# A change to a kernel

A Trainium2 kernel in raw Bass. Each change is traced through the code before it is run; then its result is given, and at the end why.

## The inputs

From the reference program:

~~~python
kernel_name = 'mk_metaformer_d2_conv_nhwc512_r4_d45907'
~~~

The reference program's inputs, by name, type and shape:

~~~text
x: float32 [8, 24, 24, 128]
L0_conv_wq_w: float32 [16, 128]
L0_conv_wq_b: float32 [16]
L0_conv_wk_w: float32 [16, 128]
L0_conv_wk_b: float32 [16]
L0_conv_wv_w: float32 [16, 128]
L0_conv_wv_b: float32 [16]
L0_conv_out_w: float32 [128, 16]
L0_conv_out_b: float32 [128]
L0_conv_w_bias_table: float32 [24, 24]
L0_ffn_router: float32 [128, 8]
L0_ffn_shared_gate: float32 [128, 64]
L0_ffn_shared_up: float32 [128, 64]
L0_ffn_shared_down: float32 [64, 128]
L0_ffn_W_gate: float32 [8, 128, 64]
L0_ffn_W_up: float32 [8, 128, 64]
L0_ffn_W_down: float32 [8, 64, 128]
L1_conv_Wq: float32 [128, 16]
L1_conv_Wk: float32 [128, 16]
L1_conv_Wv: float32 [128, 128]
L1_conv_gamma: float32 [1]
L1_ffn_switch_w: float32 [16, 128]
L1_ffn_switch_b: float32 [16]
L1_ffn_expert_w: float32 [16, 128, 128]
L1_ffn_expert_b: float32 [16, 128]
~~~

## The kernel

This version passes the check below. Parts that the changes do not touch are left out, as marked.

~~~python
from contextlib import ExitStack
import concourse.bass as bass
from concourse import mybir
F32 = mybir.dt.float32
F32R = mybir.dt.float32r
BF16 = mybir.dt.bfloat16
I32 = mybir.dt.int32
ALU = mybir.AluOpType
ACT = mybir.ActivationFunctionType
AX = mybir.AxisListType
B, S, C = 8, 24, 128
SS = S * S
N = B * SS
P = 128
NT = N // P
HID = 16
# ... lines 17 to 20 left out
E1 = 16
CAP = int(1.2 * N / E1)
SR = P
SLOTS = E1 * 3 * SR
GT = 9
CH = 3 * P
HALF = SS // 2
NB_SS = -(-SS // P)
EPS_C, EPS_T = 1e-6, 1e-5
K_ID, K_TRI, K_ONE, K_DIAG, K_SEL, K_SGN, K_PRI, K_EB = 0, 128, 256, 384, 480, 992, 994, 1026
# ... lines 31 to 35 left out
    def did(self, ins):
        ins.then_inc(self.sem, 1)
        self.n += 1
    def wait(self):
        self.eng.wait_ge(self.sem, self.base + self.n)
# ... lines 41 to 46 left out
def metaformer_kernel(nc, A, out):
    ctx = ExitStack()
    with ctx:
        def sb(name, shape, dt=F32):
            return ctx.enter_context(nc.sbuf_tensor(name, shape, dt))
# ... lines 52 to 57 left out
        def late_sem(name):
            return ctx.enter_context(nc.semaphore(name))
        def late_sems(name, n=2):
            return [late_sem(f"{name}{j}") for j in range(n)]
        R = sb("R", [P, NT, C])
        konst = sb("konst", [P, K_COLS])
        ident = konst[:, K_ID:K_ID + P]
        xn = [sb(f"xn{p}", [P, GT, C]) for p in range(2)]
        NG = NT // GT
# ... lines 67 to 70 left out
        xTf = [sb(f"xTf{p}", [P, CH]) for p in range(2)]
        wide0 = sb("wide0", [P, 2 * NB_SS * NB_SS * P])
# ... lines 73 to 75 left out
        psum = [ctx.enter_context(nc.psum_tensor(f"ps{j}", [P, 1024], F32)) for j in range(4)]
        bank = [psum[j // 2][:, (j % 2) * 512:(j % 2) * 512 + 512] for j in range(8)]
        slots = nc.dram_tensor("slots", [2 * SLOTS + N, C], F32, kind="Internal").ap()
        def norm_stats(d, src, n, p, rows, eps, var_ok, mean=0.5):
            for t in range(n):
                ins = nc.vector.bn_stats(st[p][:rows, t, :], src[:, t, :])
            norm_moments(d, ins, n, p, rows, eps, var_ok, mean)
        def norm_moments(d, ins, n, p, rows, eps, var_ok, mean=0.5):
# ... lines 84 to 96 left out
            nc.vector.tensor_scalar(m[:rows, 5, :n], m[:rows, 3, :n], 1.0 / C, eps,
                                    ALU.mult, ALU.add).then_inc(var_ok, 1)
# ... lines 99 to 102 left out
        def norm_apply(src, n, p, rows, xn_ok):
            for t in range(n):
                ins = nc.vector.tensor_scalar(xn[p][:rows, t, :], src[:, t, :], sm[p][:rows, 4, t:t + 1],
                                              rstd[p][:rows, t:t + 1], ALU.subtract, ALU.mult)
            ins.then_inc(xn_ok, 1)
        wkvq = sb("wkvq", [C, 3 * HID])
        bkvq = sb("bkvq", [G96, T96 * 3 * HID])
        wo = sb("wo", [33, C])
        tabT = sb("tabT", [G96, S])
        Wmix = sb("Wmix", [G96, G96])
        wcol = 2 * NB2 * P - P
        wstage = sb("wstage", [C, wcol + 2 * C])
        gu_w = [sb(f"gu_w{h}", [C, wcol + 2 * C], F32R) for h in range(2)]
        wd = sb("wd", [P, NB2, C])
        sel = sb("sel", [P, E2 // 2 * P], F32R)
        rt2 = sb("rt2", [C, E2])
        rt1 = sb("rt1", [C, E1])
        rb1 = sb("rb1", [P, E1])
# ... lines 121 to 126 stand in the diff
        local = ExitStack()
        ctx.callback(local.close)
        def lsb(name, shape, dt=F32):
            return local.enter_context(nc.sbuf_tensor(name, shape, dt))
        kvq = lsb("kvq", [G96, B, T96, 3 * HID])
        stage1 = ExitStack()
        ctx.callback(stage1.close)
        xall = stage1.enter_context(nc.sbuf_tensor("xall", [G96, B * T96, C], F32))
        nmr_odd = stage1.enter_context(nc.sbuf_tensor("nmr_odd", [G96, T96], F32))
        xaT = [wide0[:, p * SS:(p + 1) * SS] for p in range(2)]
        def image(i, p):
            return bass.ds(T96 * (2 * i + p), T96)
        xa_in, xn_ok, xaT_ps, xaT_ok = sems("xa_in"), sems("xn_ok"), sems("xaT_ps"), sems("xaT_ok")
# ... lines 140 to 146 stand in the diff
                for b in range(B):
                    if b >= 2:
                        sp.wait_ge(xa_in[b % 2], 16 * (b // 2))
                    sp.dma_start(xall[:, T96 * b:T96 * (b + 1), :],
                                 A["x"][b].rearrange("(t r) w c -> (r w) t c", r=4)).then_inc(xa_in[b % 2], 16)
                    if b == 1:
                        sp.dma_start(ident, A["konst"][:, K_ID:K_ID + P]).then_inc(ld, 16)
                        sp.dma_start(wkvq[:], A["wkvq"]).then_inc(ld, 16)
                        sp.dma_start(bkvq[:], A["bkvq"].to_broadcast([G96, T96 * 3 * HID])).then_inc(ld, 16)
                sp.dma_start(konst[:, K_ID + P:], A["konst"][:, K_ID + P:]).then_inc(ld2, 16)
                sp.dma_start(R[:], A["x"].rearrange("b h w c -> (b h w) c").rearrange(
                    "(t p) c -> p t c", p=P)).then_inc(ld2, 16)
                for k in range(4):
                    sp.dma_start(tabT[k * S:(k + 1) * S, :], A["tabT"]).then_inc(ld2, 16)
                sp.wait_ge(wo0, 1)
                sp.dma_start(wo[0:HID, :], A["woT"]).then_inc(ld2, 16)
                sp.dma_start(wo[32:33, :], A["ob"].rearrange("(o c) -> o c", o=1)).then_inc(ld2, 16)
                sp.dma_start(wstage[:], A["wstage"]).then_inc(ld2, 16)
                sp.dma_start(wd[:, 0:NB2 - 1, :], A["wd"].rearrange("(k p) c -> p k c", p=P)).then_inc(ld2, 16)
                sp.dma_start(wd[0:H2, NB2 - 1, :], A["wd_s"]).then_inc(ld2, 16)
                sp.dma_start(rt2[:], A["rt2"]).then_inc(ld2, 16)
                sp.dma_start(rt1[:], A["rt1"]).then_inc(ld2, 16)
                sp.dma_start(rb1[:], A["rb1"].rearrange("(o e) -> o e", o=1).to_broadcast([P, E1])).then_inc(ld2, 16)
# ... lines 170 to 175 stand in the diff
                nc.gpsimd.memset(wo[:], 0.0).then_inc(wo0, 1)
                nc.gpsimd.memset(neg_half[:], -0.5).then_inc(msk, 1)
                pool.wait_ge(msk, 1)
                with pool.Fori(0, B // 2) as i:
                    for p in range(2):
                        pool.wait_ge(var_ok[p], i + 1)
                        norm_rstd(T96, p, G96, rstd_ok[p])
                    pool.wait_ge(rstd_ok[1], 2 * i + 1)
                    nc.gpsimd.tensor_tensor(nmr_odd[:], sm[1][:G96, 4, :T96], rstd[1][:G96, :T96],
                                            ALU.mult).then_inc(rstd_ok[1], 1)
            @block.vector
            def _(dve):
                d = Steps(dve, dve1)
                def add_bias(i):
                    dve.wait_ge(ld, 16 * LOADS1)
                    for p in range(2):
                        dve.wait_ge(kvq_ps[p], i + 1)
                        nc.vector.tensor_tensor(kvq[:, 2 * i + p],
                                                bank[4 + p][:G96, :T96 * 3 * HID].rearrange("p (t d) -> p t d", t=T96),
                                                bkvq[:].rearrange("p (t d) -> p t d", t=T96),
                                                ALU.add).then_inc(kvq_ok[p], 1)
# ... lines 197 to 214 left out
            def _(pe):
                def trip(i, first=False):
                    for p in range(2):
# ... lines 218 to 220 left out
                        for t in range(T96):
                            last = nc.tensor.transpose(
# ... lines 223 to 225 left out
                    for p in range(2):
# ... lines 227 to 230 left out
                        for t in range(T96):
                            last = nc.tensor.matmul(o[:G96, t * 3 * HID:(t + 1) * 3 * HID],
# ... lines 233 to 240 left out
            def _(act):
                def trip(i, first=False):
                    act.wait_ge(rstd_ok[1], 2 * i + 2)
                    if not first:
                        act.wait_ge(xaT_ps[1], i)
                    for t in range(T96):
                        ins = nc.scalar.activation(xn[1][:G96, t, :], xall[:, image(i, 1), :][:, t, :], ACT.Identity,
                                                   bias=nmr_odd[:, t:t + 1], scale=rstd[1][:G96, t:t + 1])
                    ins.then_inc(xn_ok[1], 1)
                    for p in range(2):
                        act.wait_ge(xaT_ps[p], i + 1)
                        if not first:
                            act.wait_ge(kvq_ps[p], i)
                        nc.scalar.activation(xaT[p].rearrange("c (h n) -> c h n", h=2),
                                             psum[p][:].rearrange("c (h n) -> c h n", h=2)[:, :, :HALF],
                                             ACT.Copy).then_inc(xaT_ok[p], 1)
                trip(0, first=True)
                with act.Fori(1, B // 2) as i:
                    trip(i)
        stage1.close()
        TD = T96 * HID
# ... lines 262 to 271 left out
        TOK = (6, 7, 0, 1)
# ... lines 273 to 324 left out
            def _(act):
                nc.scalar.activation(tabT[:], tabT[:], ACT.Exp).then_inc(tab, 1)
                nc.scalar.activation(btd(eq), kv4[:, :, :, 2, :], ACT.Exp, scale=-1.0).then_inc(eqs, 1)
                act.wait_ge(ksub, 1)
                nc.scalar.activation(ek[:], ek[:], ACT.Exp).then_inc(eks, 1)
                for h in range(2):
                    act.wait_ge(mix_ps, h + 1)
                    nc.scalar.activation(mt[:, 2 * h], bank[3 * h + 2][:TD, :CH], ACT.Copy).then_inc(qTs, 1)
                nc.scalar.activation(gu_w[0][:], wstage[:], ACT.Copy).then_inc(split_h, 1)
                for g in range(2):
                    act.wait_ge(nm3, g + 1)
                    for t in range(GT):
                        ins = nc.scalar.activation(xn[g][:, t, :], R[:, GT * g + t, :], ACT.Identity,
                                                   bias=nmr3[g][:, t:t + 1], scale=rstd[g][:, t:t + 1])
                        if t % 3 == 2:
                            ins.then_inc(xn3[g], 1)
            @block.gpsimd
            def _(pool):
                nc.gpsimd.memset(ytok[:], 1.0).then_inc(ones2, 1)
                for g in range(NG):
                    pool.wait_ge(var3, g + 1)
                    norm_rstd(GT, g, P, rs3)
                    if g < 2:
                        pool.wait_ge(rs3, g + 1)
                        nc.gpsimd.tensor_tensor(nmr3[g][:], sm[g][:, 4, :], rstd[g][:], ALU.mult).then_inc(nm3, 1)
            @block.sync
            def _(sp):
                sp.wait_ge(ones2, 1)
                for h in range(2):
                    sp.wait_ge(y_ok, h + 1)
                    for t in range(T96):
                        to = ytok[0:HID, :].rearrange("d (b t n) -> d b t n", b=B, t=T96)
                        sp.dma_start(to[:, 4 * h:4 * h + 4, t, :],
                                     y[h][t * HID:(t + 1) * HID, :].rearrange("d (b n) -> d b n", b=4)
                                     ).then_inc(y_in[h], 16)
# ... lines 360 to 386 left out
        V = [sb(f"V{p}", [P, NB_SS, C + 1]) for p in range(2)]
        Q = [sb(f"Q{p}", [97, NB_SS * P], F32R) for p in range(3)]
        K = [sb(f"K{p}", [97, NB_SS * P], F32R) for p in range(3)]
# ... lines 390 to 395 left out
        local = ExitStack()
# ... lines 397 to 403 left out
        CB = [0, 1, 4, 5, 6, 7]
        TB = 4
# ... lines 406 to 449 left out
            def _(pool):
                nc.gpsimd.memset(wd[H2:P, NB2 - 1, :], 0.0).then_inc(wz3, 1)
                pool.wait_ge(wz3, 1)
                nc.gpsimd.memset(cT[:].bitcast(F32), 0.0).then_inc(cz3, 1)
# ... lines 454 to 490 left out
            def _(act):
                for i in range(TRIPS3):
                    for u in range(6):
                        q, n = u % 2, 3 * i + u // 2
                        act.wait_ge(tr3, 6 * i + u + 1)
                        if n:
                            act.wait_ge(lm3[q], n)
                        nc.scalar.activation(xTf[q][:], bank[CB[u]][:, :CH], ACT.Copy)
                        nc.scalar.activation(xTH[:, slice(CH * (6 * i + u), CH * (6 * i + u + 1))], bank[CB[u]][:, :CH],
                                             ACT.Copy).then_inc(xt3, 1)
                act.wait_ge(sl3, 1)
                nc.scalar.activation(ex8[0], d8[0], ACT.Exp).then_inc(ex3, 1)
                nc.scalar.activation(sel[:], konst[:, K_SEL:K_SEL + E2 * H2], ACT.Copy)
# ... lines 504 to 529 left out
            def _(dve):
                d = Steps(dve, dve3b)
                d.n = TOP2_STEPS
                choose(d, 1)
                weigh(d, 1)
                for b in range(NT // TB):
                    dve.wait_ge(cH3, b + 1)
                    at = slice(b * TB * P, (b + 1) * TB * P)
                    nc.vector.tensor_tensor(cT[32:32 + E2, at], bank[b % 8][:E2, :], cT[0:E2, at].bitcast(F32),
                                            ALU.subtract).then_inc(cL3, 1)
            @block.scalar
            def _(act):
                def high_weights(first, end):
                    for b in range(first, end):
                        act.wait_ge(cps3, b + 1)
                        nc.scalar.activation(cT[0:E2, b * TB * P:(b + 1) * TB * P], bank[b % 8][:E2, :],
                                             ACT.Copy).then_inc(cH3, 1)
                act.wait_ge(cz3, 1)
                high_weights(0, EARLY)
                act.wait_ge(sl3, 2)
                nc.scalar.activation(ex8[1], d8[1], ACT.Exp).then_inc(ex3, 1)
                high_weights(EARLY, NT // TB)
            @block.tensor
            def _(pe):
                for b in range(NT // TB):
                    if b == EARLY:
                        pe.wait_ge(spl3, 2)
                    if b >= 8:
                        pe.wait_ge(cL3, b - 7)
                    for t in range(TB):
                        last = nc.tensor.transpose(bank[b % 8][:E2, t * P:(t + 1) * P], weights[:, b * TB + t, :], ident)
                    last.then_inc(cps3, 1)
# ... lines 562 to 578 left out
        with nc.Block() as block:
            @block.gpsimd
            def _(pool):
                nc.gpsimd.memset(zrow[:], 0.0).then_inc(z4, 1)
                z = Steps(pool, k0)
                firsts = [(K[q][:], 0.0) for q in range(3)] + [(Q[q][64:97, :], 0.0) for q in range(3)]
                firsts += [(Q[q][r:r + 1, :], -1.0) for q in range(3) for r in (64, 96)]
                firsts += [(Q[q][:, SS:], 0.0) for q in range(3)]
                firsts += [(V[p][64:P, NB_SS - 1, :C], 0.0) for p in range(2)]
                firsts += [(V[p][:, :, C:C + 1], 1.0) for p in range(2)] + [(carry[:], 0.0)]
                firsts += [(mx[p][:], 0.0) for p in range(2)] + [(nomax[:], 0.0)]
                firsts += [(pt_tiles[p][64:P, NB_SS - 1, :], 0.0) for p in range(2)]
                firsts += [(pt_tiles[0][:, :, SS:], 0.0), (pt_tiles[1][:, :, :P - SS % P], 0.0)]
                for ap, value in firsts:
                    z.did(nc.gpsimd.memset(ap.bitcast(F32), value))
                    z.wait()
                for g in range(BEFORE):
                    pool.wait_ge(var5, g + 1)
                    norm_rstd(GT, g, P, rs5)
            @block.sync
            def _(sp):
                sp.wait_ge(z4, 1)
                for k in range(SLOTS // (SR * 12)):
                    sp.dma_start(slots[k * SR * 12:(k + 1) * SR * 12, :].rearrange("(p t) c -> p t c", t=12),
                                 zrow[:SR]).then_inc(zf4, 16)
                for k in range(NT // 12):
                    first = SLOTS + k * P * 12
                    sp.dma_start(slots[first:first + P * 12, :].rearrange("(p t) c -> p t c", t=12),
                                 zrow[:]).then_inc(zf4, 16)
                sp.wait_ge(zf4, 16 * ZFILLS)
# ... lines 609 to 694 left out
            def _(dve):
# ... lines 696 to 725 left out
                def ahead(u):
                    if u < 6:
                        g = u // 3
                        for t in range(3 * (u % 3), 3 * (u % 3) + 3):
                            ins = nc.vector.bn_stats(st[g][:, t, :], R[:, GT * g + t, :])
                        if u % 3 == 2:
                            norm_moments(f, ins, GT, g, P, EPS_C, var5)
                    elif u < 9:
                        if u == 6:
                            dve.wait_ge(rs5, 1)
                        for t in range(3 * (u - 6), 3 * (u - 6) + 3):
                            ins = nc.vector.tensor_scalar(xn[0][:, t, :], R[:, t, :], sm[0][:, 4, t:t + 1],
# ... lines 738 to 749 left out
        GN = GT * P
        JB = [(k * P, min(P, SS - k * P)) for k in range(NB_SS)]
        PT = pt_tiles
        PT_AT = [0, P - SS % P]
# ... lines 754 to 756 left out
        gidx = sb("gidx", [P, NT], I32)
        prob = sb("prob", [P, NT])
        local = ExitStack()
# ... lines 760 to 766 left out
        oh = [lsb(f"oh{p}", [P, GT, E1], BF16) for p in range(2)]
        lg = [lsb(f"lg{p}", [P, GT, E1]) for p in range(2)]
        lx = [lsb(f"lx{p}", [P, GT, E1]) for p in range(2)]
        w1 = [lsb(f"w1_{p}", [P, GT, E1]) for p in range(2)]
        cm = [lsb(f"cm{p}", [P, 8, GT]) for p in range(2)]
        sidx = [lsb(f"sidx{p}", [P, GT], I32) for p in range(2)]
        var6, rs6, xn6, t_ps, t_hi, t_lo, qk_ps, sh_ok, st_ok, qk_in = (
            late_sem(n) for n in "var6 rs6 xn6 t_ps t_hi t_lo qk_ps sh_ok st_ok qk_in".split())
        qk_in = [qk_in, late_sem("qk_in1")]
        no_max = late_sem("no_max")
        v_ps, v_ok, e_ps, mx_ok, mT, mH, mL, et_ps, pt_ok, pv, o_ok, k6 = (
            late_sem(n) for n in "v_ps v_ok e_ps mx_ok mT mH mL et_ps pt_ok pv o_ok k6".split())
        l_tr, l_xt, l_ps, lg_ok, d6, ex6, oh6, cnt6, cr6, sx6, rr5, r6 = (
# ... lines 780 to 785 stand in the diff
            g, odd = n // 2, n % 2
            if not odd:
                return [(k * P, m, GT * g + k, 0) for k, (_, m) in enumerate(JB)]
            return [(0, P // 2, GT * g + NB_SS - 1, P // 2)] + [
                ((k + 1) * P, P, GT * g + NB_SS + k, 0) for k in range(NB_SS - 1)]
        def tiles(g):
            return slice(GT * g, GT * (g + 1))
        def ahead(n):
            g, chunks = ((n + 3) // 2, (0, 1)) if n % 2 else ((n + 2) // 2, (2,))
            return (g, chunks) if 0 <= g < NG else (None, ())
        def behind(n, lag):
            g = (n - lag) // 2
            return g if (n - lag) % 2 == 0 and 0 <= g < NG else None
        def xn_buffer(g):
# ... lines 800 to 805 stand in the diff
            return c.unsqueeze(2).to_broadcast([P, GT, E1])
        with nc.Block() as block:
            @block.gpsimd
            def _(pool):
                for g in range(BEFORE, NG):
# ... lines 811 to 816 left out
                    for t in range(GT):
                        ins = nc.gpsimd.tensor_scalar(xn[p][:, t, :], R[:, GT * g + t, :], sm[p][:, 4, t:t + 1],
                                                      rstd[p][:, t:t + 1], ALU.subtract, ALU.mult)
                    ins.then_inc(xn5, 1)
                def scatter(g, ts):
                    if ts[0] == 0:
                        pool.wait_ge(sx6, g + 1)
                    for t in ts:
                        nc.gpsimd.indirect_dma_start(
                            slots, bass.IndirectOffsetOnAxis(sidx[g % 2][:, t:t + 1], 0),
                            xn_buffer(g)[:, t, :], None).then_inc(sc6[g % 2], 16)
                def rstd6(g):
# ... lines 829 to 834 left out
                    nc.gpsimd.tensor_tensor(nmr[p][:], sm[p][:, 4, :], rstd[p][:], ALU.mult).then_inc(rs6, 1)
                rstd6(0)
                rstd6(1)
                scatter(0, range(GT))
                rstd6(2)
                scatter(1, range(0, SPLIT))
# ... lines 841 to 849 stand in the diff
                    sp.sem_clear(done)
                for n in range(B):
                    q = n % 3
                    sp.wait_ge(st_ok, n + 1)
                    if n >= 3:
                        sp.wait_ge(et_ps, NB_SS * (n - 2))
                    sp.dma_start(Q[q][0:64, :SS].bitcast(F32), sQK[n % 2][0:64, :].bitcast(F32)).then_inc(qk_in[n % 2], 16)
                    sp.dma_start(K[q][0:64, :SS].bitcast(F32), sQK[n % 2][64:128, :].bitcast(F32)).then_inc(
# ... lines 858 to 863 stand in the diff
                o_step = Steps(dve, rr5)
                r = Steps(dve, r6)
                def apply5(g):
                    p = g % 2
                    dve.wait_ge(rs5, g + 1)
                    norm_apply(R[:, tiles(g), :], GT, p, P, xn5)
                def maximum(n, k):
                    m = JB[k][1]
                    dve.wait_ge(e_ps, NB_SS * n + k + 1)
# ... lines 873 to 876 left out
                def stack(n):
# ... lines 878 to 880 left out
                    nc.vector.scalar_tensor_tensor(
                        sQK[n % 2][:].rearrange("r (h n) -> r h n", h=2), halves(psum[2]), konst[:, K_SGN + 1:K_SGN + 2],
                        sH[n % 2][:].bitcast(F32).rearrange("r (h n) -> r h n", h=2),
                        ALU.mult, ALU.subtract).then_inc(st_ok, 1)
# ... lines 885 to 888 left out
                def attended(n, ks):
                    blocks = i_blocks(n)
                    dve.wait_ge(pv, NB_SS * n + ks[-1] + 1)
                    for k in ks:
                        _, m, _, lo = blocks[k]
                        at = k % 3 * (C + 1) + C
# ... lines 895 to 897 left out
                    for k in ks:
                        _, m, tile, lo = blocks[k]
                        o = bank[6 + k // 3][lo:lo + m, k % 3 * (C + 1):k % 3 * (C + 1) + C]
                        at = R[lo:lo + m, tile, :]
                        nc.vector.scalar_tensor_tensor(at, o, rs[n % 2][lo:lo + m, k:k + 1], at,
                                                       ALU.mult, ALU.add).then_inc(o_ok, 1)
                def low_halves(n):
                    g, chunks = ahead(n)
                    for c in chunks:
                        dve.wait_ge(t_hi, 3 * g + c + 1)
                        at = slice(g * GN + c * CH, g * GN + (c + 1) * CH)
# ... lines 909 to 934 left out
                def route_slot(g):
# ... lines 936 to 941 left out
                    r.wait()
                    r.did(nc.vector.tensor_reduce(c[:, 2], w1[p][:], AX.X, ALU.add))
                def place_counts(g):
# ... lines 945 to 950 left out
                    nc.vector.tensor_tensor(carry[:, 1 - p], bank[4][:, GT * E1:(GT + 1) * E1], carry[:, p],
                                            ALU.add).then_inc(cr6, 1)
                def place_sums(g):
                    p = g % 2
                    c = cm[p]
                    r.wait()
                    r.did(nc.vector.tensor_tensor(w1[p][:], lg[p][:], oh[p][:], ALU.mult))
                    dve.wait_ge(ex6, g + 1)
                    r.did(nc.vector.tensor_reduce(c[:, 3], lx[p][:], AX.X, ALU.add))
                    r.wait()
                    r.did(nc.vector.tensor_reduce(c[:, 4], w1[p][:], AX.X, ALU.add))
                    r.did(nc.vector.reciprocal(prob[:, tiles(g)], c[:, 3]))
                def place_index(g):
                    p = g % 2
# ... lines 965 to 970 stand in the diff
                    r.did(nc.vector.tensor_tensor(c[:, 6], c[:, 6], trash, ALU.subtract))
                    r.wait()
                    r.did(nc.vector.tensor_tensor(c[:, 6], c[:, 6], c[:, 5], ALU.mult))
                    r.wait()
                    r.did(nc.vector.tensor_tensor(c[:, 6], c[:, 6], trash, ALU.add))
                    r.wait()
                    if g >= 2:
                        dve.wait_ge(sc6[p], 16 * GT * (g // 2))
                    nc.vector.tensor_copy(sidx[p][:], c[:, 6]).then_inc(sx6, 1)
                    r.did(nc.vector.scalar_tensor_tensor(gidx[:, tiles(g)], c[:, 5], float(SLOTS + N), c[:, 6],
# ... lines 981 to 985 left out
                for n in range(-2, LAST):
                    stats = n + 2 if n in (0, 1) else behind(n, 3)
                    for k in range(NB_SS):
# ... lines 989 to 992 left out
                        if stats is not None and k < 3:
# ... lines 994 to 1001 left out
                            for t in range(3 * k, 3 * k + 3):
                                ins = nc.vector.bn_stats(st[stats % 2][:, t, :], R[:, GT * stats + t, :])
# ... lines 1004 to 1018 left out
                    if 0 <= n + 1 < B:
                        low_row(n + 1)
                    if behind(n, 6) is not None:
                        place_sums(behind(n, 6))
                        place_index(behind(n, 6))
                    if behind(n, 5) is not None:
                        add_bias(behind(n, 5), 2)
                    if n > -2:
# ... lines 1027 to 1032 stand in the diff
                    g, chunks = ahead(n)
                    for c in chunks:
                        act.wait_ge(t_ps, 3 * g + c + 1)
                        nc.scalar.activation(hT[:, g * GN + c * CH:g * GN + (c + 1) * CH], bank[4 + c % 2][:, :CH],
                                             ACT.Copy).then_inc(t_hi, 1)
                def router_copy(g, c):
# ... lines 1039 to 1045 stand in the diff
                        if 0 <= n < B:
                            m = JB[k][1]
                            act.wait_ge(et_ps, NB_SS * n + k + 1)
                            if k == 0 and n >= 2:
                                act.wait_ge(pv, NB_SS * (n - 1))
                            at = slice(PT_AT[n % 2], PT_AT[n % 2] + SS)
                            nc.scalar.activation(PT[n % 2][:m, k, at].rearrange("j (h n) -> j h n", h=2),
                                                 halves(psum[0], m), ACT.Exp).then_inc(pt_ok, 1)
                        if k == 0 and 0 <= n + 2 < B:
# ... lines 1055 to 1057 left out
                            nc.scalar.activation(sH[n % 2][:].rearrange("r (h n) -> r h n", h=2), halves(psum[2]),
                                                 ACT.Copy, scale=konst[:, K_SGN:K_SGN + 1]).then_inc(sh_ok, 1)
# ... lines 1060 to 1066 left out
                        if g is not None and k < 3:
                            if k == 0:
                                act.wait_ge(rs6, 2 * g + 2)
                                if g == NG - 1:
                                    act.wait_ge(pv, NB_SS * (B - 1))
                                elif g >= 2:
                                    act.wait_ge(sc6[g % 2], 16 * GT * (g // 2))
                                else:
                                    act.wait_ge(t_ps, 3 * (g + 3))
                            for t in range(3 * k, 3 * k + 3):
                                ins = nc.scalar.activation(xn_buffer(g)[:, t, :], R[:, GT * g + t, :], ACT.Identity,
                                                           bias=nmr[g % 2][:, t:t + 1], scale=rstd[g % 2][:, t:t + 1])
                            ins.then_inc(xn6, 1)
                        if k == 3 and 0 <= n < B:
                            act.wait_ge(v_ps, n + 1)
                            if n >= 2:
                                act.wait_ge(pv, NB_SS * (n - 1))
                            for kk, (_, m) in enumerate(JB):
                                at = kk // 4 * 512 + kk % 4 * C
                                ins = nc.scalar.activation(V[n % 2][:m, kk, :C], psum[2][:m, at:at + C], ACT.Copy,
                                                           scale=gam[:m])
                            ins.then_inc(v_ok, 1)
                    if 0 <= n + 1 < B:
                        act.wait_ge(mT, n + 2)
                        nc.scalar.activation(K[(n + 1) % 3][64:65, :SS], psum[1][0:1, :SS], ACT.Copy).then_inc(mH, 1)
# ... lines 1092 to 1097 stand in the diff
                def banks_empty():
                    for kind, read in (("T", t_lo), ("QK", st_ok), ("V", v_ok), ("L", lg_ok), ("C", cr6)):
                        if issued[kind]:
                            pe.wait_ge(read, issued[kind])
                def transposes(n):
                    g, chunks = ahead(n)
                    if chunks:
                        pe.wait_ge(xn5, g + 1)
                        banks_empty()
                    for c in chunks:
                        for t in range(3):
                            last = nc.tensor.transpose(bank[4 + c % 2][:, t * P:(t + 1) * P], xn[g % 2][:, 3 * c + t, :],
                                                       ident)
                        last.then_inc(t_ps, 1)
                        issued["T"] += 1
                def project_qk(n):
                    banks_empty()
                    w = slice(W_QK, W_QK + C)
                    for h in range(2):
                        o = psum[2][:, h * 512:h * 512 + HALF]
                        at = slice(n * SS + h * HALF, n * SS + (h + 1) * HALF)
                        nc.tensor.matmul(o, gu_w[0][:, w], hT[:, at], start=True, stop=False)
                        nc.tensor.matmul(o, gu_w[0][:, w], lT[:, at], start=False, stop=False)
                        last = nc.tensor.matmul(o, gu_w[1][:, w], hT[:, at], start=False, stop=True)
                    last.then_inc(qk_ps, 1)
                    issued["QK"] += 1
                def project_v(n):
                    banks_empty()
                    w = slice(W_V, W_V + C)
                    for k, (j0, m) in enumerate(JB):
                        o = psum[2][:m, k // 4 * 512 + k % 4 * C:k // 4 * 512 + k % 4 * C + C]
                        at = slice(n * SS + j0, n * SS + j0 + m)
                        nc.tensor.matmul(o, hT[:, at], gu_w[0][:, w], start=True, stop=False)
                        nc.tensor.matmul(o, lT[:, at], gu_w[0][:, w], start=False, stop=False)
                        last = nc.tensor.matmul(o, hT[:, at], gu_w[1][:, w], start=False, stop=True)
                    last.then_inc(v_ps, 1)
                    issued["V"] += 1
                def energies(n, k):
# ... lines 1136 to 1146 left out
                    for h in range(2):
                        last = nc.tensor.matmul(psum[e_pair(n, k)][:, h * 512:h * 512 + HALF], K[n % 3][:, i0:i0 + P],
                                                Q[n % 3][:, h * HALF:(h + 1) * HALF], start=True, stop=True)
                    last.then_inc(e_ps, 1)
                def energies_T(n, k):
# ... lines 1152 to 1156 left out
                    for h in range(2):
                        last = nc.tensor.matmul(psum[0][:, h * 512:h * 512 + HALF], Q[n % 3][:, j0:j0 + P],
                                                K[n % 3][:, h * HALF:(h + 1) * HALF], start=True, stop=True)
                    last.then_inc(et_ps, 1)
                def maxima_row(n):
                    pe.wait_ge(mx_ok, NB_SS * (n + 1))
                    for k, (i0, _) in enumerate(JB):
                        last = nc.tensor.transpose(psum[1][:, i0:i0 + P], mx[n % 2][:, k:k + P], ident)
                    last.then_inc(mT, 1)
                def attend(n, k):
# ... lines 1167 to 1170 left out
                    if k in (0, 3) and n:
                        pe.wait_ge(o_ok, NB_SS * (n - 1) + (3 if k == 0 else NB_SS))
                    for jk in range(NB_SS):
                        last = nc.tensor.matmul(bank[6 + k // 3][:, k % 3 * (C + 1):(k % 3 + 1) * (C + 1)],
                                                PT[n % 2][:, jk, i0:i0 + P], V[n % 2][:, jk, :],
                                                start=jk == 0, stop=jk == NB_SS - 1)
                    last.then_inc(pv, 1)
                def router_transposes(g, c):
# ... lines 1179 to 1181 left out
                    elif c == 2 and l_bank(g, c) is not bank[0]:
                        banks_empty()
                    elif c == 2 and 2 * g + 5 > B + 2:
                        pe.wait_ge(lg_ok, 3 * g)
                    for t in range(3):
                        last = nc.tensor.transpose(l_bank(g, c)[:, t * P:(t + 1) * P],
                                                   xn_buffer(g)[:, 3 * c + t, :], ident)
                    last.then_inc(l_tr, 1)
                    issued["L"] += 1
                def logits(g, c):
# ... lines 1192 to 1198 stand in the diff
                    pe.wait_ge(k6, 2)
                    pe.wait_ge(oh6, g + 1)
                    o = bank[4]
                    nc.tensor.matmul(o[:, :GT * E1], tri[:], oh[g % 2][:].rearrange("p t e -> p (t e)"),
                                     start=True, stop=False, skip_group_check=True)
                    for t in range(GT):
                        later = GT - t
                        last = nc.tensor.matmul(
                            o[:, (t + 1) * E1:(GT + 1) * E1].rearrange("p (k e) -> p k e", e=E1), ones[:],
                            oh[g % 2][:, t:t + 1, :].to_broadcast([P, later, E1]),
                            start=False, stop=t == GT - 1, skip_group_check=True)
                    last.then_inc(cnt6, 1)
                    issued["C"] += 1
                transposes(-3)
                for n in range(-2, LAST):
                    g = behind(n, 5)
                    for k in range(NB_SS):
# ... lines 1216 to 1229 left out
                        if k == 3 and 0 <= n < B:
                            project_v(n)
                        if k == (4 if n < B else 1) and g is not None:
                            router_transposes(g, 2)
                        if k == 4 and behind(n, 6) is not None:
                            counts(behind(n, 6))
                        if 0 <= n - 1 < B and k == NB_SS - 1:
                            attend(n - 1, k)
                    if 0 <= n + 1 < B:
                        maxima_row(n + 1)
# ... lines 1240 to 1276 stand in the diff
                    if e >= NBANK:
                        pe.wait_ge(ye7, e - NBANK + 1)
                    for t in range(3):
# ... lines 1280 to 1331 stand in the diff
    row = np.arange(P)
    k[:, K_ID:K_ID + P] = np.eye(P)
    k[:, K_TRI:K_TRI + P] = row[:, None] <= row[None, :]
    k[:, K_ONE:K_ONE + P] = 1
    k[:G96, K_DIAG:K_DIAG + G96] = row[:G96, None] // S == row[None, :G96] // S
# ... lines 1337 to 1371 left out
def kernel(**inputs):
# ... lines 1373 to 1377 left out
    A = {n[3:]: nc.dram_tensor(n, a.shape, mybir.dt.from_np(a.dtype), kind="ExternalInput").ap()
# ... lines 1379 to 1383 left out
~~~

## The check

Each version is built for the chip and then run in the instruction-level simulator with its race detector on. The run must end, and the outputs must be finite and agree with the reference within bounds. A version can fail by a data race, a semaphore race, a deadlock, NaN or inf, wrong values, a read of memory that it has not written, or a refusal by the build. The simulator fills memory that was never written with NaN and refuses most reads of bytes that still belong to an earlier tile.

## Change 1, to the kernel above

~~~diff
--- before.py
+++ after.py
@@ -121,6 +121,7 @@
         gam = sb("gam", [P, 1])
         ew = sb("ew", [C, E1, C])
         eb = sb("eb", [P, E1, C])
+        ebr = sb("ebr", [E1, C])
         W_QK, W_V = wcol, wcol + C
         ld = sem("ld")
         ld2 = sem("ld2")
@@ -140,7 +141,7 @@
         var_ok, rstd_ok, kvq_ps, kvq_ok = sems("var_ok"), sems("rstd_ok"), sems("kvq_ps"), sems("kvq_ok")
         dve1, msk = sem("dve1"), sem("msk")
         wo0 = sem("wo0")
-        LOADS1, LOADS2 = 3, 2 + 4 + 11
+        LOADS1, LOADS2 = 3, 2 + 4 + 12
         with nc.Block() as block:
             @block.sync
             def _(sp):
@@ -170,6 +171,7 @@
                 sp.dma_start(gam[:], A["gam"].rearrange("(o e) -> o e", o=1).to_broadcast([P, 1])).then_inc(ld2, 16)
                 sp.dma_start(ew[:], A["ew"]).then_inc(ld2, 16)
                 sp.dma_start(eb[:], A["eb"].rearrange("(o e) c -> o e c", o=1).to_broadcast([P, E1, C])).then_inc(ld2, 16)
+                sp.dma_start(ebr[:], A["eb"]).then_inc(ld2, 16)
                 sp.wait_ge(ld2, 16 * LOADS2)
             @block.gpsimd
             def _(pool):
@@ -780,6 +782,28 @@
             late_sem(n) for n in "l_tr l_xt l_ps lg_ok d6 ex6 oh6 cnt6 cr6 sx6 rr5 r6".split())
         sc6 = late_sems("sc6")
         early.close()
+        NBANK = 4
+        ROUTED = NG - 1
+        DENSE = tuple(range(GT * ROUTED, NT))
+        NXE, NYE = 9, 6
+        xe = [lsb(f"xe{e}", [SR, 3, C]) for e in range(NXE)]
+        fetched = [xn[0][:], xn[1][:], wide0[:, GT * C:2 * GT * C].rearrange("p (t c) -> p t c", c=C)]
+        xeT = [wide0[:, 2 * GT * C + q * CH:2 * GT * C + (q + 1) * CH] for q in range(NBANK)]
+        spare = wide0[:SR, 2 * GT * C + NBANK * CH:]
+        ye = [spare[:, e * CH:(e + 1) * CH].rearrange("p (t c) -> p t c", c=C) for e in range(NYE)]
+        dense_w = lsb("dense_w", [P, GT, E1])
+        drop_w = lsb("drop_w", [P, GT])
+        wT = lsb("wT", [E1, GT * P])
+        xT3 = [xTf[0], xTf[1], lsb("xT3", [P, CH])]
+        in7, st7 = late_sems("in7", E1), late_sem("st7")
+        tr7, xt7, ym7, ye7 = (late_sem(n) for n in "tr7 xt7 ym7 ye7".split())
+        dw9, wt9, wc9, q9, s9, b9 = (late_sem(n) for n in "dw9 wt9 wc9 q9 s9 b9".split())
+        NPART = NT // 3
+        ga8 = late_sems("ga8", ROUTED * 3)
+        r8, d8o, o8 = late_sem("r8"), late_sem("d8o"), late_sem("o8")
+        rows_in = slots[0:SLOTS, :].rearrange("(e p t) c -> e p t c", e=E1, t=3)
+        rows_out = slots[SLOTS + N:, :].rearrange("(e p t) c -> e p t c", e=E1, t=3)
+        out_t = out.rearrange("b h w c -> (b h w) c").rearrange("(t p) c -> p t c", p=P)
         def halves(ap, rows=P):
             return ap[:rows].rearrange("r (h n) -> r h n", h=2)[:, :, :HALF]
         def i_blocks(n):
@@ -800,6 +824,8 @@
             return xn[g % 2] if g < NG - 1 else wide0[:, :GT * C].rearrange("p (t c) -> p t c", c=C)
         def l_bank(g, c):
             return bank[0] if c == 2 and 2 * g + 5 > B else bank[4 + c % 2]
+        def router_in(g, c):
+            return xT3[c] if g == ROUTED else xTf[(3 * g + c) % 2]
         def e_pair(n, k):
             return 1 if n else 1 - k % 2
         def per_expert(c):
@@ -841,9 +867,12 @@
                 rstd6(3)
                 scatter(1, range(SPLIT, GT))
                 scatter(2, range(GT))
-                scatter(3, range(GT))
-                for p in range(2):
-                    pool.wait_ge(sc6[p], 16 * GT * 2)
+                pool.wait_ge(pv, NB_SS * B)
+                pool.wait_ge(st7, 16 * E1)
+                for t in range(GT * ROUTED):
+                    nc.gpsimd.indirect_dma_start(
+                        fetched[t // GT][:, t % GT, :], None, slots,
+                        bass.IndirectOffsetOnAxis(gidx[:, t:t + 1], 0)).then_inc(ga8[t // 3], 16)
             @block.sync
             def _(sp):
                 for done in early_sems:
@@ -858,6 +887,21 @@
                         qk_in[n % 2], 16)
                     if n >= 3:
                         sp.dma_start(K[q][64:97, :SS].bitcast(F32), nomax[:]).then_inc(no_max, 16)
+                sp.wait_ge(sc6[0], 16 * GT * 2)
+                sp.wait_ge(sc6[1], 16 * GT)
+                for e in range(E1):
+                    if e >= NXE:
+                        sp.wait_ge(tr7, e - NXE + 1)
+                    sp.dma_start(xe[e % NXE][:], rows_in[e]).then_inc(in7[e], 16)
+                for part in range(ROUTED * 3):
+                    at = slice(3 * part, 3 * part + 3)
+                    sp.wait_ge(r8, part + 1)
+                    sp.dma_start(out_t[:, at, :], R[:, at, :]).then_inc(o8, 16)
+                for c in range(3):
+                    at = slice(GT * ROUTED + 3 * c, GT * ROUTED + 3 * c + 3)
+                    sp.wait_ge(d8o, c + 1)
+                    sp.dma_start(out_t[:, at, :], R[:, at, :]).then_inc(o8, 16)
+                sp.wait_ge(o8, 16 * NPART)
             @block.vector
             def _(dve):
                 d = Steps(dve, dve5)
@@ -965,6 +1009,13 @@
                     c = cm[p]
                     r.wait()
                     r.did(nc.vector.tensor_scalar(c[:, 5], c[:, 4], float(CAP), None, ALU.is_le))
+                    if g == ROUTED:
+                        r.wait()
+                        r.did(nc.vector.tensor_tensor(c[:, 6], c[:, 5], prob[:, tiles(g)], ALU.mult))
+                        r.wait()
+                        nc.vector.tensor_tensor(dense_w[:], oh[p][:], per_expert(c[:, 6]), ALU.mult).then_inc(dw9, 1)
+                        nc.vector.tensor_tensor(drop_w[:], prob[:, tiles(g)], c[:, 6], ALU.subtract).then_inc(dw9, 1)
+                        return
                     r.did(nc.vector.scalar_tensor_tensor(c[:, 6], c[:, 4], -1.0, c[:, 2], ALU.add, ALU.add))
                     r.wait()
                     trash = konst[:, K_N:K_N + NT][:, tiles(g)]
@@ -1027,6 +1078,44 @@
                         low_halves(n)
                     if 0 <= n - 1 < B:
                         attended(n - 1, (3, 4))
+                for e in range(E1):
+                    dve.wait_ge(ym7, e + 1)
+                    if e >= NYE:
+                        dve.wait_ge(st7, 16 * (e - NYE + 1))
+                    nc.vector.tensor_tensor(ye[e % NYE], bank[NBANK + e % NBANK][:SR, :CH].rearrange("p (t c) -> p t c", c=C),
+                                            eb[:SR, e:e + 1, :].to_broadcast([SR, 3, C]), ALU.add).then_inc(ye7, 1)
+                def combine(part):
+                    dve.wait_ge(ga8[part], 16 * 3)
+                    for t in range(3 * part, 3 * part + 3):
+                        ins = nc.vector.scalar_tensor_tensor(R[:, t, :], fetched[t // GT][:, t % GT, :], prob[:, t:t + 1],
+                                                             R[:, t, :], ALU.mult, ALU.add)
+                    ins.then_inc(r8, 1)
+                count = 0
+                def add_to(t, of, weight):
+                    nonlocal count
+                    if count >= 3:
+                        dve.wait_ge(s9, count - 2)
+                    at = R[:, GT * ROUTED + t, :]
+                    nc.vector.scalar_tensor_tensor(at, of, weight, at, ALU.mult, ALU.add).then_inc(s9, 1)
+                    count += 1
+                dve.wait_ge(dw9, 2)
+                for c in range(3):
+                    for t in range(3 * c, 3 * c + 3):
+                        add_to(t, xn_buffer(ROUTED)[:, t, :], drop_w[:, t:t + 1])
+                    for quad in range(4):
+                        dve.wait_ge(q9, 4 * c + quad + 1)
+                        for e in range(4):
+                            for t in range(3 * c, 3 * c + 3):
+                                add_to(t, bank[3 * (quad % 2) + t % 3][:, e * C:(e + 1) * C],
+                                       dense_w[:, t, 4 * quad + e:4 * quad + e + 1])
+                    dve.wait_ge(b9, c + 1)
+                    dve.wait_ge(s9, count)
+                    at = slice(GT * ROUTED + 3 * c, GT * ROUTED + 3 * c + 3)
+                    nc.vector.tensor_tensor(R[:, at, :], R[:, at, :],
+                                            bank[6 + c % 2][:, :CH].rearrange("p (t c) -> p t c", c=C),
+                                            ALU.add).then_inc(d8o, 1)
+                    for part in range(3 * c, 3 * c + 3):
+                        combine(part)
             @block.scalar
             def _(act):
                 def high_halves(n):
@@ -1039,7 +1128,7 @@
                     act.wait_ge(l_tr, 3 * g + c + 1)
                     if 3 * g + c >= 2:
                         act.wait_ge(l_ps, 3 * g + c - 1)
-                    nc.scalar.activation(xTf[(3 * g + c) % 2][:], l_bank(g, c)[:, :CH], ACT.Copy).then_inc(l_xt, 1)
+                    nc.scalar.activation(router_in(g, c)[:], l_bank(g, c)[:, :CH], ACT.Copy).then_inc(l_xt, 1)
                 for n in range(-3, LAST):
                     g = behind(n, 4)
                     for k in range(NB_SS):
@@ -1092,6 +1181,23 @@
                     if behind(n, 5) is not None:
                         router_copy(behind(n, 5), 2)
                     high_halves(n)
+                def store(e):
+                    act.wait_ge(ye7, e + 1)
+                    act.dma_start(rows_out[e], ye[e % NYE]).then_inc(st7, 16)
+                act.wait_ge(pv, NB_SS * B)
+                for e in range(E1):
+                    q = e % NBANK
+                    act.wait_ge(tr7, e + 1)
+                    if e >= NBANK:
+                        act.wait_ge(ym7, e - NBANK + 1)
+                    nc.scalar.activation(xeT[q], bank[q][:, :3 * SR], ACT.Copy).then_inc(xt7, 1)
+                    if e >= 2:
+                        store(e - 2)
+                for e in range(E1 - 2, E1):
+                    store(e)
+                act.wait_ge(wt9, 1)
+                nc.scalar.activation(wT[:, :8 * P], psum[3][:E1, :], ACT.Copy)
+                nc.scalar.activation(wT[:, 8 * P:], bank[0][:E1, :P], ACT.Copy).then_inc(wc9, 1)
             @block.tensor
             def _(pe):
                 issued = dict(T=0, QK=0, V=0, L=0, C=0)
@@ -1192,7 +1298,7 @@
                     pe.wait_ge(l_xt, 3 * g + c + 1)
                     for t in range(3):
                         last = nc.tensor.matmul(l_bank(g, c)[:, CH + t * E1:CH + (t + 1) * E1],
-                                                xTf[(3 * g + c) % 2][:, t * P:(t + 1) * P], rt1[:], start=True, stop=True)
+                                                router_in(g, c)[:, t * P:(t + 1) * P], rt1[:], start=True, stop=True)
                     last.then_inc(l_ps, 1)
                 def counts(g):
                     banks_empty()
@@ -1240,37 +1346,6 @@
                     if g is not None:
                         logits(g, 2)
                     transposes(n)
-        local.close()
-        local = ExitStack()
-        ctx.callback(local.close)
-        NBANK = 4
-        xe = [lsb(f"xe{e}", [SR, 3, C]) for e in range(E1)]
-        spare = wide0[:SR, 2 * GT * C + NBANK * CH:]
-        ye = [spare[:, e * CH:(e + 1) * CH].rearrange("p (t c) -> p t c", c=C) if e < 6
-              else lsb(f"ye{e}", [SR, 3, C])[:] for e in range(E1)]
-        xeT = [wide0[:, 2 * GT * C + q * CH:2 * GT * C + (q + 1) * CH] for q in range(NBANK)]
-        in7, st7 = late_sems("in7", E1), late_sem("st7")
-        tr7, xt7, ym7, ye7 = (late_sem(n) for n in "tr7 xt7 ym7 ye7".split())
-        NPART = NT // 3
-        ga8 = late_sems("ga8", NPART)
-        r8, o8 = late_sem("r8"), late_sem("o8")
-        rows_in = slots[0:SLOTS, :].rearrange("(e p t) c -> e p t c", e=E1, t=3)
-        rows_out = slots[SLOTS + N:, :].rearrange("(e p t) c -> e p t c", e=E1, t=3)
-        out_t = out.rearrange("b h w c -> (b h w) c").rearrange("(t p) c -> p t c", p=P)
-        fetched = [xn[0][:], xn[1][:]] + [wide0[:, p * GT * C:(p + 1) * GT * C].rearrange("p (t c) -> p t c", c=C)
-                                          for p in range(2)]
-        with nc.Block() as block:
-            @block.sync
-            def _(sp):
-                for e in range(E1):
-                    sp.dma_start(xe[e][:], rows_in[e]).then_inc(in7[e], 16)
-                for part in range(NPART):
-                    at = slice(3 * part, 3 * part + 3)
-                    sp.wait_ge(r8, part + 1)
-                    sp.dma_start(out_t[:, at, :], R[:, at, :]).then_inc(o8, 16)
-                sp.wait_ge(o8, 16 * NPART)
-            @block.tensor
-            def _(pe):
                 def product(e):
                     q = e % NBANK
                     pe.wait_ge(xt7, e + 1)
@@ -1280,52 +1355,45 @@
                         last = nc.tensor.matmul(bank[NBANK + q][:SR, t * C:(t + 1) * C],
                                                 xeT[q][:, t * SR:(t + 1) * SR], ew[:, e, :], start=True, stop=True)
                     last.then_inc(ym7, 1)
+                banks_empty()
+                pe.wait_ge(o_ok, NB_SS * B)
                 for e in range(E1):
                     q = e % NBANK
                     pe.wait_ge(in7[e], 16)
                     if e >= NBANK:
                         pe.wait_ge(xt7, e - NBANK + 1)
                     for t in range(3):
-                        last = nc.tensor.transpose(bank[q][:, t * SR:(t + 1) * SR], xe[e][:, t, :], ident[:SR, :SR])
+                        last = nc.tensor.transpose(bank[q][:, t * SR:(t + 1) * SR], xe[e % NXE][:, t, :], ident[:SR, :SR])
                     last.then_inc(tr7, 1)
                     if e >= 2:
                         product(e - 2)
                 for e in range(E1 - 2, E1):
                     product(e)
-            @block.scalar
-            def _(act):
-                def store(e):
-                    act.wait_ge(ye7, e + 1)
-                    act.dma_start(rows_out[e], ye[e]).then_inc(st7, 16)
-                for e in range(E1):
-                    q = e % NBANK
-                    act.wait_ge(tr7, e + 1)
-                    if e >= NBANK:
-                        act.wait_ge(ym7, e - NBANK + 1)
-                    nc.scalar.activation(xeT[q], bank[q][:, :3 * SR], ACT.Copy).then_inc(xt7, 1)
-                    if e >= 4:
-                        store(e - 4)
-                for e in range(E1 - 4, E1):
-                    store(e)
-            @block.vector
-            def _(dve):
-                for e in range(E1):
-                    dve.wait_ge(ym7, e + 1)
-                    nc.vector.tensor_tensor(ye[e], bank[NBANK + e % NBANK][:SR, :CH].rearrange("p (t c) -> p t c", c=C),
-                                            eb[:SR, e:e + 1, :].to_broadcast([SR, 3, C]), ALU.add).then_inc(ye7, 1)
-                for part in range(NPART):
-                    dve.wait_ge(ga8[part], 16 * 3)
-                    for t in range(3 * part, 3 * part + 3):
-                        ins = nc.vector.scalar_tensor_tensor(R[:, t, :], fetched[t // GT][:, t % GT, :], prob[:, t:t + 1],
-                                                             R[:, t, :], ALU.mult, ALU.add)
-                    ins.then_inc(r8, 1)
-            @block.gpsimd
-            def _(pool):
-                pool.wait_ge(st7, 16 * E1)
-                for t in range(NT):
-                    nc.gpsimd.indirect_dma_start(
-                        fetched[t // GT][:, t % GT, :], None, slots,
-                        bass.IndirectOffsetOnAxis(gidx[:, t:t + 1], 0)).then_inc(ga8[t // 3], 16)
+                pe.wait_ge(dw9, 2)
+                pe.wait_ge(ye7, E1)
+                for t in range(GT):
+                    o = psum[3][:E1, t * P:(t + 1) * P] if t < 8 else bank[0][:E1, :P]
+                    last = nc.tensor.transpose(o, dense_w[:, t, :], ident)
+                last.then_inc(wt9, 1)
+                for c in range(3):
+                    for quad in range(4):
+                        if (c, quad) >= (0, 2):
+                            pe.wait_ge(s9, 51 * ((4 * c + quad - 2) // 4) + 3 + 12 * ((4 * c + quad - 2) % 4 + 1))
+                        elif quad == 0:
+                            pe.wait_ge(wc9, 1)
+                        for t in range(3):
+                            last = nc.tensor.matmul(bank[3 * (quad % 2) + t], xT3[c][:, t * P:(t + 1) * P],
+                                                    ew[:, 4 * quad:4 * quad + 4, :].rearrange("c e f -> c (e f)"),
+                                                    start=True, stop=True)
+                        last.then_inc(q9, 1)
+                    if c >= 2:
+                        pe.wait_ge(d8o, c - 1)
+                    for t in range(3):
+                        last = nc.tensor.matmul(bank[6 + c % 2][:, t * P:(t + 1) * P],
+                                                wT[:, (3 * c + t) * P:(3 * c + t + 1) * P], ebr[:],
+                                                start=True, stop=True)
+                    last.then_inc(b9, 1)
+        local.close()
 def constants():
     import numpy as np
     k = np.zeros((P, K_COLS), np.float32)
~~~

### Trace

1. Hunks in order.
 - `ebr` [16,128] is added, with one more load on `ld2`; `LOADS2` goes from 17 to 18.
 - The stage-7 names move into the attention block: `xe` shrinks to 9 buffers and `ye` to 6. New are `dense_w`, `drop_w`, `wT`, `xT3`, and semaphores `dw9 wt9 wc9 q9 s9 b9 d8o`. `ga8` has 9 members.
 - `router_in` picks the buffer for group 3.
 - Pool drops `scatter(3)`, waits on `pv` and `st7`, then gathers 27 tiles.
 - SP loads `xe` and stores `out`.
 - `place_index(3)` ends in dense weights.
 - DVE gains the expert bias loop, `combine`, `add_to`; ACT gains `xeT` copies, stores and `wT`; PE gains experts and dense products in banks 0 to 7. The block boundary and `local.close()` go.

2. Load count. 2+4+12 = 18, with one `ebr` DMA added, and `ld2` is awaited only at its total. `ebr` is first read in the `b9` matmuls, after that wait. This closes.

3. `wide0` columns. 2·5·5·128 = 6400. Group 3's `xn_buffer` is 0:1152, `fetched[2]` is 1152:2304, `xeT` is 2304:3840, and six `ye` of 384 fill 3840:6144. No overlap among them. PT lived there: ACT and Pool wait for `pv` ≥ 5·8 = 40, and DVE writes `ye` only after `ym7`, which PE raises after its last `attend`. Those matmuls complete in program order according to the Trainium skill's TensorE page. Closed.

4. Router staging. `router_in(3,0)` is `xTf[0]`, while item 8, (2,2), also used `xTf[0]`. ACT waits `l_ps` ≥ 3·3+0-1 = 8, which covers items 0 to 7 only. Can copy 9 overwrite item 8's operand? ACT also waits `l_tr` ≥ 10. PE issues `logits(2,2)` at the end of n=9, with `g = behind(n, 5)`, and group 3's transposes only when `behind(n, 5)` is 3, at n=11. PE completion order puts item 8 before that increment. Copy 10 to `xTf[1]` needs `l_ps` ≥ 9, past item 7. `xT3[2]` is fresh. The buffer change holds.

5. Dense weights. `prob` is written with `r.did`, and `place_index` opens with `r.wait()`. `c[:,6]` = keep·prob, then another wait. `dense_w` and `drop_w` = prob - keep·prob raise `dw9` to 2; DVE and PE both wait for 2. The value becomes R + drop·x + the sum over e of w·(x·ew) + w·eb, as required. Skipping `sidx`/`gidx` for group 3 is matched by no scatter and no gather for it.

6. Scatter completion. SP waits `sc6[0]` ≥ 16·9·2 = 288 (groups 0 and 2) and `sc6[1]` ≥ 144 (group 1). These are full totals, so every row has landed before `rows_in` is read. Pool's later gather follows through `in7`, PE, ACT, DVE and `st7`. Closed.

7. `xe` reuse. For e=9 SP waits `tr7` ≥ 1, for e=15 `tr7` ≥ 7: the transpose of e-9 is done. Every e has its own `in7[e]`, awaited at 16. No count is shared here.

8. PSUM entry. `banks_empty()` covers T, QK, V, L and C; `o_ok` ≥ 40 frees banks 6 and 7. After the experts, `ye7` ≥ 16 frees banks 4 to 7 and the last products' `xt7` ≥ 16 frees banks 0 to 3. The nine `wT` transposes use banks 6, 7 and 0; `wc9` gates the first dense product and, through PE order, the bias product in bank 6.

9. Dense trips. Quads use banks 0-2 and 3-5. (0,2) waits 3+12 = 15 on `s9`: three drops plus quad 0. (1,0): 39; (1,1): 51; (1,2): 51+15 = 66; (2,3): 102+27 = 129. Each equals the end of the quad that last used the banks. `add_to` returns to one R tile every third operation and waits `count - 2`, so count 3 needs 1. The final add waits for the whole count. Bias bank 6 is reused at c=2 behind `d8o` ≥ 1. These counts agree.

10. `ye` reuse. The six buffers are new: before, each expert had its own. DVE has
 `if e >= NYE: dve.wait_ge(st7, 16 * (e - NYE + 1))`,
 and every store has
 `act.dma_start(rows_out[e], ye[e % NYE]).then_inc(st7, 16)`.
 At e=6 the wait is 16 and `ye[0]` is rewritten. Which stores may be in flight then? ACT issues store 0 in trip 2 after `ye7` ≥ 1, store 1 in trip 3 after `ye7` ≥ 2, store 2 in trip 4. Their waits name `ye7`, `tr7` and `ym7` only; none names completion of an earlier store. DVE can have finished experts 0 to 5, so several stores can be issued without store 0 having ended.

11. Does one queue make `st7` ≥ 16 mean store 0? The Trainium skill's DMA page says no: engines finish independently, completion is not FIFO for one issuing engine, and two DMAs in flight on one semaphore can meet a threshold before the earlier one has landed. For example, 12 increments from store 0 and 4 from store 1 make 16 while store 0 still reads `ye[0]`. DVE then overwrites it. The middle wait, e=10 at 80, and the last, e=15 at 160, have the same form, with later stores able to contribute.

12. Could another wait order store 0 before the e=6 write? Pool's `st7` ≥ 256 is a total and comes later. DVE's other wait is `ym7` ≥ 7, from PE, which needs `xt7` and for bank reuse `ye7`; none of these depends on a finished store. SP's loads depend on `tr7`. The threshold stands alone. Removing the old sixteen-buffer layout is what made a partial count necessary; formerly `st7` was awaited only at 256.

13. Remaining places. `ga8[part]` receives exactly three gathers and is awaited at 48; 9 parts match `range(ROUTED * 3)`. `o8` is awaited at 16·12. Stores issue before ACT's `wt9` wait, so Pool reaches 256 without the dense work, and no cycle appears. The SBUF total cannot be formed because several allocations are left out.

14. Weighing. Bank counts, dense arithmetic and wait cycles hold. The open fault is the intermediate `st7` threshold, which increments of different stores can meet; the overwrite of `ye` is its consequence. The ambiguous wait is met first, so a semaphore race is the forecast. The remaining doubt is whether the check treats stores on one queue as ordered.

Verdict before the run: it fails with a semaphore race (chance of passing: 24 in 100).

### Result

The version failed with a semaphore race.

~~~text
SemaphoreRace: DVE (I-3185) waits for semaphore $237 st7 >= 16, which can be met by Activation (I-3872) (incremented it to 16) and also by Activation (I-3896) (incremented it to 96): on hardware the wait may pass after either.
~~~

## Trying a fix

Steps 10 and 11 found this. DVE (I-3185) waiting for `st7` >= 16 is the e=6 wait; Activation (I-3872), reaching 16, is store 0, and Activation (I-3896), reaching 96 = 16·6, is store 5. Each store must wait for all earlier stores.

~~~diff
--- before.py
+++ after.py
@@ -1184,4 +1184,6 @@
                 def store(e):
                     act.wait_ge(ye7, e + 1)
+                    if e:
+                        act.wait_ge(st7, 16 * e)
                     act.dma_start(rows_out[e], ye[e % NYE]).then_inc(st7, 16)
                 act.wait_ge(pv, NB_SS * B)
~~~

Store e is issued only after all 16·e increments of its predecessors, so every DVE threshold from 16 to 160 names finished stores. No cycle arises: store e-2, issued in ACT trip e, waits only for stores already issued, and DVE expert e needs store e-6. No semaphore or SBUF is added. Less overlap of stores is accepted. A second fault hidden in the dense section or a left-out line remains the main risk. Chance of passing: 84 in 100.

The patched version passed the check.

The run confirms that the reported race is gone and no second fault shows; the patched version was not run on a chip. The patch cures the fault but orders more than needed: each store now waits for all earlier ones, giving up the overlap between stores. "Each store must wait for all earlier stores" is too strong, since one semaphore per `ye` buffer would also do. DVE's rewrite at e needs just store e-6.

## Why change 1 failed

The deciding rule comes from the Trainium skill's DMA page: completion is not FIFO for an issuing engine, so a partial count on a semaphore shared by DMAs in flight does not say which has finished. Before the change each expert had its own `ye` buffer, and `st7` was awaited at its total alone.

A chip can be harmed: by that page DVE may overwrite `ye[0]` while store 0 still reads it, and expert 0's rows in `slots` go wrong. No chip run shows it.

The trace in hindsight. Steps 10 to 12 decided it, and they hold. The recounted thresholds hold too: 16 at e=6, 80 at e=10, 160 at e=15, and the 15, 39, 51, 66 and 129 on `s9`. The result settles step 14's doubt for this wait: the check does not treat the `st7` increments of these stores on one queue as ordered. Step 3 rests on left-out lines for where PT lies in `wide0`, and step 4 for the trips that issue the first router chunks; the patched version keeps the `l_ps` wait of 8 that step 4 examined, and the check accepted it. Step 13 rightly forms no SBUF total. Step 1 is wrong that `local.close()` goes: the diff moves the call to the end of the merged block, and this has no part in the failure. The trace named no second fault, and the run of the patched version showed none.

To carry over. When a change makes DMA source buffers rotate, check each new partial-count wait: if several of those DMAs can be in flight on one semaphore, the count does not say which has finished, even with a single issuing engine.
